# A change to a kernel

A Trainium2 kernel in Tile. Each change is traced through the code before it is run; then its result is given, and at the end why.

## The inputs

The reference program's inputs, by name, type and shape:

~~~text
x: float32 [32, 128, 1024]
ctx_4096: float32 [32, 128, 1024]
mask_Bx1x4096_ff1: float32 [32, 1, 1024]
L0_xattn_W_in: float32 [384, 128]
L0_xattn_b_in: float32 [384]
L0_xattn_W_out: float32 [128, 128]
L0_xattn_b_out: float32 [128]
L1_xattn_W1: float32 [6, 6]
L1_xattn_g1: float32 [6]
L1_xattn_b1: float32 [6]
L1_xattn_W2: float32 [3, 6]
L1_xattn_g2: float32 [3]
L1_xattn_b2: float32 [3]
L1_xattn_W3: float32 [1, 3]
L1_xattn_g3: float32 [1]
L1_xattn_b3: float32 [1]
~~~

## The kernel

This version passes the check below. Parts that the changes do not touch are left out, as marked.

~~~python
import math
from contextlib import ExitStack, contextmanager
import concourse.bass as bass
import concourse.tile as tile
from concourse import mybir
from concourse.masks import make_identity
from concourse._compat import with_exitstack
F32 = mybir.dt.float32
U32 = mybir.dt.uint32
I32 = mybir.dt.int32
BF16 = mybir.dt.bfloat16
F16 = mybir.dt.float16
AF = mybir.ActivationFunctionType
ALU = mybir.AluOpType
AX = mybir.AxisListType
P = 128
HEADS = 8
CHUNK = 64
KNN = 30
EPS = 1e-5
TINY = 1e-20
NEG = -1e9
OFF = 1536.0
# ... lines 24 to 29 stand in the diff
    traced = block.bb.instructions
    last = traced[-1]
    yield
    assert tc.nc.cur_bb is block
    start = next(k for k in reversed(range(len(traced))) if traced[k] is last) + 1
    before = {}
    for i in traced[start:]:
        if i.engine in before:
            tc.add_manual_dep(
                i,
                before[i.engine].name,
                mybir.DependencyInfo(
# ... lines 42 to 45 left out
        before[i.engine] = i
@with_exitstack
def kernel_body(ctx: ExitStack, tc: tile.TileContext, aps: dict, out: bass.AP):
    nc = tc.nc
    x_d, ctx_d, mask_d = aps["x"], aps["ctx_4096"], aps["mask_Bx1x4096_ff1"]
    B, C, T = x_d.shape
    assert C == P and T == 1024
    NJ = T // P
    NH = T // 512
    NCH = T // CHUNK
    E = NJ * KNN
    SL = 32
    DH = C // HEADS
    const = ctx.enter_context(tc.tile_pool(name="const", bufs=1))
    cx_first = const.tile([P, T], F32, tag="cx_first", name="cx_first")
    nc.sync.dma_start(cx_first, ctx_d[0])
    dram = ctx.enter_context(tc.tile_pool(name="dram", bufs=1, space=bass.MemoryType.DRAM))
    ident = const.tile([P, P], F32, tag="ident", name="ident")
# ... lines 64 to 79 stand in the diff
    nc.vector.memset(avg, 1.0 / P)
    ones3 = const.tile([P, P], BF16, tag="ones3", name="ones3")
    nc.vector.memset(ones3, 0.0)
    nc.vector.memset(ones3[0:3, :], 1.0)
    pieces = []
    left = NEG
    for _ in range(3):
        m, e = math.frexp(left)
        piece = math.ldexp(round(m * 256.0), e - 8)
        pieces.append(piece)
        left -= piece
    assert left == 0.0
    neg3 = const.tile([P, 1], F32, tag="neg3", name="neg3")
    nc.gpsimd.memset(neg3, pieces[2])
    for i in (1, 0):
        nc.gpsimd.affine_select(
            out=neg3, in_=neg3, compare_op=ALU.is_ge, fill=pieces[i], base=-1 - i,
            pattern=[[0, 1]], channel_multiplier=1,
        )
    pi = const.tile([P, 4], I32, tag="pi", name="pi")
    nc.gpsimd.iota(pi[:, 0:1], pattern=[[0, 1]], base=0, channel_multiplier=1)
    nc.vector.tensor_scalar(pi[:, 1:2], pi[:, 0:1], 7, None, ALU.bitwise_and)
    nc.vector.tensor_scalar(pi[:, 2:3], pi[:, 0:1], 31, None, ALU.bitwise_and)
    pf = const.tile([P, 8], F32, tag="pf", name="pf")
    nc.vector.tensor_copy(pf[:, 0:3], pi[:, 0:3])
    pcol, lo_p = pf[:, 0:1], pf[:, 3:4]
    nc.vector.tensor_scalar(pf[:, 5:6], pf[:, 2:3], 24.0, None, ALU.is_lt)
# ... lines 107 to 112 stand in the diff
    nc.vector.tensor_scalar(pi[:, 3:4], pi[:, 0:1], 3, None, ALU.logical_shift_right)
    nc.vector.tensor_copy(pf[:, 6:7], pi[:, 3:4])
    for j in range(NJ):
        for n, (col, base) in enumerate(((pf[:, 6:7], OFF + 16 * j), (pcol, 128 * j))):
            nc.vector.tensor_scalar_add(
                own2[:, j, n, :], col.to_broadcast([P, 2]), float(base)
            )
    def column(name, value):
        t = const.tile([P, 1], F32, tag=name, name=name)
        nc.vector.memset(t, value)
        return t
    near8 = column("near8", OFF - 7.0 / 16.0)
    log_less = column("log_less", 5.0 * math.log(2.0))
    least_side = column("least_side", 1e-18)
    nought_up = column("nought_up", 1e-30)
    ident1 = const.tile([P, P], F16, tag="ident1", name="ident1")
    nc.vector.tensor_copy(ident1, ident)
    ident8 = const.tile([P, P], F16, tag="ident8", name="ident8")
    nc.vector.tensor_scalar_mul(ident8, ident, -8.0)
    offs = const.tile([P, 1], F32, tag="offs", name="offs")
    nc.vector.memset(offs, 8.0 * OFF)
    nc.vector.memset(offs[0:SL], -OFF)
    sel = const.tile([P, 4, 3], F32, tag="sel", name="sel")
    nc.gpsimd.memset(sel, 1.0)
    nc.gpsimd.affine_select(
        out=sel, in_=sel, compare_op=ALU.is_ge, fill=0.0, base=0,
        pattern=[[-32, 4], [-8, 3]], channel_multiplier=1,
    )
    nc.gpsimd.affine_select(
        out=sel, in_=sel, compare_op=ALU.is_ge, fill=0.0, base=7,
        pattern=[[32, 4], [8, 3]], channel_multiplier=-1,
    )
    sel2 = sel.rearrange("p e c -> p (e c)")
    win = const.tile([P, 3 * C], F32, tag="win", name="win")
    nc.sync.dma_start(win, aps["W_inT"])
    wout = const.tile([P, C], F32, tag="wout", name="wout")
    nc.sync.dma_start(wout, aps["W_outT"])
    cols = const.tile([P, 5], F32, tag="cols", name="cols")
    b_in = aps["L0_xattn_b_in"]
    for i in range(3):
        nc.sync.dma_start(cols[:, i : i + 1], b_in[i * C : (i + 1) * C].unsqueeze(1))
# ... lines 154 to 161 stand in the diff
        if len(w.shape) == 2:
            w = w.rearrange("a b -> (a b)")
        nc.sync.dma_start(t, w.partition_broadcast(P))
        return t
    w1 = spread("W1", 36).rearrange("p (j f) -> p j f", f=6)
    w2 = spread("W2", 18)
    w3 = spread("W3", 3)
    bn_w = [(spread(f"g{i}", n), spread(f"b{i}", n)) for i, n in ((1, 6), (2, 3), (3, 1))]
    wm = const.tile([P, 6, 1], F32, tag="wm", name="wm")
    nc.vector.tensor_reduce(wm, w1[:, :, 3:6], AX.X, ALU.add)
    nc.vector.tensor_scalar_mul(wm, wm, -1.0 / 3.0)
    we = const.tile([P, 6, 3], F32, tag="we", name="we")
    nc.vector.tensor_add(we, w1[:, :, 0:3], w1[:, :, 3:6])
    nc.vector.tensor_add(we, we, wm.to_broadcast([P, 6, 3]))
    NQ = 40
    NR = P * E // NQ
    assert NR * NQ == P * E and NR % 2 == 0 and NR // 2 <= 512
    def places(name, groups, channels):
        t = const.tile([P, groups, channels, 10], F32, tag=name, name=name)
        nc.gpsimd.memset(t, 0.0)
        nc.gpsimd.affine_select(
            out=t, in_=t, compare_op=ALU.not_equal, fill=1.0, base=0,
            pattern=[[-P // groups, groups], [-10, channels], [-1, 10]], channel_multiplier=1,
        )
        own = const.tile([P, channels], F32, tag=f"{name}_c", name=f"{name}_c")
        nc.vector.tensor_reduce(own, t.rearrange("p r c q -> p c r q"), AX.XY, ALU.add)
        own_q = const.tile([P, 10], F32, tag=f"{name}_q", name=f"{name}_q")
# ... lines 189 to 191 left out
    _, own_n, own_q6 = places("at6", 2, 6)
    own_q = const.tile([P, 4, 10], F32, tag="own_q", name="own_q")
    nc.vector.tensor_reduce(own_q, at3.rearrange("p r c q -> p r q c"), AX.X, ALU.add)
    def of_channel(name, own, w, n):
        t = const.tile(list(w.shape), F32, tag=f"{name}_t", name=f"{name}_t")
        c = const.tile([P, n], F32, tag=name, name=name)
# ... lines 198 to 200 left out
    def matrix(name, own, own_q, w, n, width):
        m = const.tile([P, width], F32, tag=name, name=name)
# ... lines 203 to 210 left out
    kv = const.tile([P, 6, 6], F32, tag="kv", name="kv")
    tot = const.tile([P, 6, 1], F32, tag="tot", name="tot")
# ... lines 213 to 226 left out
    mx3 = const.tile([P, 64], F32, tag="mx3", name="mx3")
    nc.vector.memset(mx3, 0.0)
    nc.vector.tensor_scalar(
        mx3[:, 0:NQ], own_q.rearrange("p r q -> p (r q)"),
        of_channel("mx3_w", own_c, w3.unsqueeze(1), 1), None, ALU.mult,
    )
    avg_c = const.tile([P, 4, 32], F32, tag="avg_c", name="avg_c")
# ... lines 234 to 240 left out
    avg_h = const.tile([P, P], F32, tag="avg_h", name="avg_h")
    nc.gpsimd.memset(avg_h, 0.5 / NQ)
    for last, beyond in ((NQ - 1, 0.0), (63, 0.5 / NQ), (64 + NQ - 1, 0.0)):
        nc.gpsimd.affine_select(
            out=avg_h, in_=avg_h, compare_op=ALU.is_ge, fill=beyond, base=last,
            pattern=[[0, P]], channel_multiplier=-1,
        )
    def root(pool, dst, v, shape, tag):
        rc = pool.tile(shape, F32, tag=f"{tag}_rc", name=f"{tag}_rc")[0 : dst.shape[0]]
        nc.scalar.activation(dst, v, AF.Sqrt)
        nc.vector.reciprocal(rc, dst)
        nc.vector.tensor_mul(rc, rc, v)
        nc.vector.tensor_add(rc, rc, dst)
# ... lines 254 to 260 stand in the diff
        for b in range(B)
    ]
    nb_d = [
        dram.tile([4, 2 * SL, NJ, 32], BF16, tag=f"nb_{b}", name=f"nb_{b}") for b in range(B)
    ]
    st1 = const.tile([P, 6, B, 6], F32, tag="st1", name="st1")
    with ExitStack() as part:
        p1 = part.enter_context(tc.tile_pool(name="p1", bufs=1))
        p2 = part.enter_context(tc.tile_pool(name="p2", bufs=2))
        p3 = part.enter_context(tc.tile_pool(name="p3", bufs=3))
        ps_pd = part.enter_context(tc.tile_pool(name="ps_pd", bufs=2, space=bass.MemoryType.PSUM))
# ... lines 272 to 282 stand in the diff
            for name, rows in (("mb3", mb3s), ("nx3", nx3s)):
                m = p1.tile([P, T], BF16, tag=f"{name}{i}", name=f"{name}{i}")
                nc.gpsimd.memset(m, 0.0)
                rows.append(m)
        def load_ctx(b):
            if b == 0:
                cx = cx_first
            else:
                cx = p2.tile([P, T], F32, tag="cx", name=f"cx_{b}")
                nc.sync.dma_start(cx, ctx_d[b])
            per[b] = dict(cx=cx)
        def load_mask(b):
            mb = p2.tile([P, T], F32, tag="mb", name=f"mb_{b}")
            nc.sync.dma_start(mb, mask_d[b, 0].partition_broadcast(P))
            per[b].update(mb=mb)
        def load_rest(b):
            xb = p2.tile([P, T], F32, tag="xb", name=f"xb_{b}")
            nc.sync.dma_start(xb, x_d[b])
            per[b].update(xb=xb)
        def squares(b):
            cx = per[b]["cx"]
            sq = p1.tile([P, T], F32, tag="sq", name=f"sq_{b}")
# ... lines 305 to 309 left out
            tf = p2.tile([P, 3, NJ], F32, tag="tf", name=f"tf_{b}")
            nc.scalar.copy(tf, pc[:, :, 0:3].rearrange("p j c -> p c j"))
            per[b].update(sq=sq, tf=tf)
        def sum_squares(b):
            sq = per[b]["sq"]
# ... lines 315 to 320 left out
            nf = p1.tile([P, NJ], F32, tag="nf", name=f"nf_{b}")
            nc.scalar.copy(nf, pn)
            per[b].update(nf=nf)
        def split_squares(b):
            nf = per[b]["nf"]
            n3 = p1.tile([P, NJ, 4], BF16, tag="n3", name=f"n3_{b}")
# ... lines 327 to 330 left out
            per[b].update(n3=n3)
        def turn_squares(b):
            n3 = per[b]["n3"]
# ... lines 334 to 336 left out
            nc.scalar.copy(nx3s[b % 2][0:3, :], pt)
        def split_channels(b):
            tp = p2.tile([P, 3, 32], BF16, tag="tp", name=f"tp_{b}", bufs=3)
            tf = per[b]["tf"]
# ... lines 341 to 346 left out
            rel = p2.tile([P, 3, E], F32, tag="rel", name=f"rel_{b}")
            per[b].update(tp=tp, rel=rel)
        def mask_bias(b):
            for h in range(NH):
                sl = slice(h * 512, (h + 1) * 512)
                nc.gpsimd.tensor_scalar(
                    mb3s[b % 2][0:3, sl], per[b]["mb"][0:3, sl], 0.0, neg3[0:3, :],
                    ALU.is_le, ALU.mult,
                )
        def values(b):
            cx = per[b]["cx"]
            vx = vxs[b % 2]
            for g in range(NCH // 8):
                ps = ps_1.tile([P, 8, 4, DH], F32, tag="ps1", name=f"ps_v_{b}_{g}")
                for c in range(8):
                    t0 = (g * 8 + c) * CHUNK
                    for d in range(2):
                        nc.tensor.matmul(
                            ps[d * CHUNK : (d + 1) * CHUNK, c, :, :],
                            cx[:, t0 : t0 + CHUNK],
                            win[:, 2 * C : 3 * C].rearrange(
                                "p (a e f) -> p a e f", e=2, f=DH
                            )[:, :, d, :],
                            start=True,
                            stop=True,
                        )
                for d in range(2):
                    rows = slice(d * CHUNK, (d + 1) * CHUNK)
                    nc.scalar.copy(vx[rows, g * 8 : g * 8 + 8, :, d, :], ps[rows])
        def project(b, h):
            cx = per[b]["cx"]
            sl = slice(h * 512, (h + 1) * 512)
            qT = p2.tile([P, 512], F32, tag="qT", name=f"qT_{b}_{h}")
# ... lines 380 to 393 stand in the diff
            qT, kx = proj[b, h]
            sc = ps_sc.tile([P, HEADS, CHUNK], F32, tag="sc", name=f"sc_{s}")
            for e in range(2):
                te = pr * P + e * CHUNK
                tg = h * 512 + te
                dst = sc[e * CHUNK : (e + 1) * CHUNK, :, :]
                nc.tensor.matmul(
                    dst, qT[:, te : te + CHUNK], kx[:, :, te : te + CHUNK],
                    start=True, stop=False,
                )
                nc.tensor.matmul(
                    dst,
                    ones3[:, 0:CHUNK],
                    mb3s[b % 2][:, tg : tg + CHUNK]
                    .unsqueeze(1)
                    .to_broadcast([P, HEADS, CHUNK]),
# ... lines 410 to 412 left out
            pairs[s] = sc
        def exponents(s):
            sc = pairs[s]
            mx = p2.tile([P, HEADS], F32, tag="mx", name=f"mx_{s}")
            nc.vector.tensor_reduce(mx, sc, AX.X, ALU.max, negate=True)
            pr_t = p2.tile([P, HEADS, CHUNK], F32, tag="pr", name=f"pr_{s}")
            sm = p2.tile([P, HEADS, 1], F32, tag="sm", name=f"sm_{s}")
            for i in range(HEADS):
                nc.scalar.activation(
                    pr_t[:, i, :], sc[:, i, :], AF.Exp, bias=mx[:, i : i + 1],
                    accum_out=sm[:, i, :],
                )
            pairs[s] = (pr_t, sm)
        def normalize(s):
            pr_t, sm = pairs[s]
            nc.vector.reciprocal(sm, sm)
            nc.gpsimd.tensor_mul(pr_t, pr_t, sm.to_broadcast([P, HEADS, CHUNK]))
        def turned(s):
            flat = pairs[s][0].rearrange("p h k -> p (h k)")
# ... lines 432 to 434 left out
            pairs[s] = pt
        def turned_copy(s):
            pts = p2.tile([P, 4, P], F32, tag="pts", name=f"pts_{s}")
            nc.scalar.copy(pts, pairs[s])
            pairs[s] = pts
        def attend(s):
            b, h, pr = s // NJ, s % NJ // 4, s % 4
            pts = pairs.pop(s)
            if pr == 0:
                outs[b, h] = p2.tile([P, 512], F32, tag="ots", name=f"ots_{b}_{h}")
            ot = ps_1.tile([P, P], F32, tag="ps1", name=f"ps_ot_{s}")
            for e in range(2):
                ch = (h * 512 + pr * P) // CHUNK + e
                o0 = e * CHUNK
                for hp in range(4):
                    nc.tensor.matmul(
                        ot[hp * 32 : (hp + 1) * 32, o0 : o0 + CHUNK],
                        vxs[b % 2][:, ch, hp, :, :],
# ... lines 453 to 456 left out
            nc.scalar.activation(
                outs[b, h][:, pr * P : (pr + 1) * P], ot, AF.Identity, bias=bv
            )
        def attended(b, h):
            y = ps_1.tile([P, 512], F32, tag="ps1", name=f"ps_y_{b}_{h}")
            nc.tensor.matmul(y, wout, outs.pop((b, h)), start=True, stop=True)
            ys = p2.tile([P, 512], F32, tag="ys", name=f"ys_{b}_{h}", bufs=1)
            nc.scalar.activation(ys, y, AF.Identity, bias=bo)
            outs[b, h] = ys
        def residual(b, h):
            xb, mb = per[b]["xb"], per[b]["mb"]
            sl = slice(h * 512, (h + 1) * 512)
            ys = outs.pop((b, h))
            nc.gpsimd.tensor_mul(ys, ys, mb[:, sl])
            nc.gpsimd.tensor_add(xb[:, sl], xb[:, sl], ys)
        def moments1(b, h):
            xb = per[b]["xb"]
            if h == 0:
                norms[b] = p2.tile([P, NH, 6], F32, tag="lnst", name=f"lnst_{b}")
            nc.vector.bn_stats(norms[b][:, h, :], xb[:, h * 512 : (h + 1) * 512])
        def norm1(b):
            mv = p2.tile([P, 2], F32, tag="lnmv", name=f"lnmv_{b}")
            nc.vector.bn_aggr(mv, norms[b])
            sd = p2.tile([P, 1], F32, tag="lnsd", name=f"lnsd_{b}")
            nc.gpsimd.tensor_scalar(mv[:, 1:2], mv[:, 1:2], EPS, None, ALU.add)
            norms[b] = (mv, sd)
        def norm_log(b):
            mv, sd = norms[b]
            nc.scalar.activation(sd, mv[:, 1:2], AF.Ln)
        def norm_root(b):
            mv, sd = norms[b]
            nc.scalar.activation(sd, sd, AF.Exp, scale=-0.5)
        def norm_step(b):
            mv, sd = norms[b]
            rc = p2.tile([P, 1], F32, tag="lnrc", name=f"lnrc_{b}")
            nc.gpsimd.tensor_mul(rc, sd, sd)
            nc.gpsimd.tensor_mul(rc, rc, mv[:, 1:2])
            nc.gpsimd.tensor_scalar(rc, rc, -0.5, 1.5, ALU.mult, ALU.add)
            nc.gpsimd.tensor_mul(sd, sd, rc)
            nc.gpsimd.tensor_scalar(mv[:, 0:1], mv[:, 0:1], sd, -1.0, ALU.mult, ALU.mult)
        def norm4(b):
            mv, sd = norms.pop(b)
            r = per[b]["xb"]
            nc.scalar.activation(r, r, AF.Identity, bias=mv[:, 0:1], scale=sd)
            nc.sync.dma_start(x1_d[b], r)
        def transposed(b):
            r = per[b]["xb"]
            xt = p1.tile([P, T], F32, tag="xt", name=f"xt_{b}")
            for g in range(NJ // 4):
                px = ps_1.tile([P, 512], F32, tag="ps1", name=f"ps_x_{b}_{g}")
# ... lines 507 to 512 left out
                nc.scalar.copy(xt[:, g * 512 : (g + 1) * 512], px)
            nc.sync.dma_start(xt_d[b], xt)
        def distances(s):
            b, j = s // NJ, s % NJ
            cx, nx3 = per[b]["cx"], nx3s[b % 2]
            pds = []
            for h in range(NH):
                pd = ps_pd.tile([P, 512], F32, tag="pd", name=f"pd_{s}_{h}")
                sl = slice(h * 512, (h + 1) * 512)
# ... lines 522 to 525 left out
                pds.append(pd)
            near[s] = pds
        def distances_copy(s):
            ds = p2.tile([P, T], F32, tag="ds", name=f"ds_{s}")
            for h, pd in enumerate(near[s]):
                nc.scalar.copy(ds[:, h * 512 : (h + 1) * 512], pd)
            top = p3.tile([P, SL], F32, tag="top", name=f"top_{s}")
            idx = p3.tile([P, SL], U32, tag="idx", name=f"idx_{s}")
            near[s] = (ds, top, idx)
        def eight(s, i):
            ds, top, idx = near[s]
            sl = slice(i * 8, (i + 1) * 8)
            nc.vector.max(top[:, sl], ds)
            nc.vector.max_index(idx[:, sl], top[:, sl], ds)
# ... lines 540 to 552 stand in the diff
            near[s] = pt
        def spread_indices(s):
            b, j = s // NJ, s % NJ
            ht = p3.tile([2 * SL, P], BF16, tag="ht", name=f"ht_{s}")
            nc.scalar.activation(ht, near[s], AF.Identity, bias=offs[0 : 2 * SL, :])
            d = hl_d[b][j]
            nc.sync.dma_start(d, ht)
            nc.sync.dma_start(
                nb_d[b].rearrange("a s j g -> s a j g")[:, :, j, :],
                ht.rearrange("s (a g) -> s a g", a=4),
            )
            hb = p2.tile([P, SL * P], BF16, tag="hb", name=f"hb_{s}")
            nc.sync.dma_start(hb, d[0:SL, :].rearrange("s n -> (s n)").partition_broadcast(P))
            lb = p3.tile([P, 8 * P], BF16, tag="lb", name=f"lb_{s}")
            for e in range(4):
                nc.sync.dma_start(
                    lb[e * 32 : (e + 1) * 32, :],
                    d[SL + e * 8 : SL + (e + 1) * 8, :]
                    .rearrange("s n -> (s n)")
# ... lines 572 to 581 stand in the diff
                for i in range(3):
                    for e in range(4):
                        nc.tensor.matmul(
                            pg[e * 32 : (e + 1) * 32, :],
                            tp[:, i, :],
                            oh[:, e * 1024 + r * 512 : e * 1024 + (r + 1) * 512],
                            start=(i == 0),
                            stop=(i == 2),
# ... lines 590 to 595 stand in the diff
            nc.scalar.activation(lb, lb, AF.Relu, bias=1.0, scale=-1.0)
        def evicted(s):
            lb, pgs = near[s]
            mk = p2.tile([P, 8, P], F32, tag="mk", name=f"mk_{s}")
            for r, pg in enumerate(pgs):
                nc.scalar.copy(
                    mk[:, r * 4 : r * 4 + 4, :].rearrange("p k n -> p (k n)"), pg
                )
            near[s] = (lb, mk)
        def masked(s):
            lb, mk = near[s]
            for r in range(2):
                half = mk[:, r * 4 : r * 4 + 4, :].rearrange("p k n -> p (k n)")
                nc.gpsimd.tensor_mul(half, half, lb[:, r * 512 : (r + 1) * 512])
        def summed(s):
            mk = near[s][1]
            pr = ps_1.tile([P, SL, 3], F32, tag="psr", name=f"ps_r_{s}", bufs=1)
# ... lines 613 to 620 left out
            near[s] = pr
        def found(s):
            got = p2.tile([P, SL, 3], F32, tag="got", name=f"got_{s}")
            nc.scalar.copy(got, near[s])
            near[s] = got
        def relative(s):
            b, j = s // NJ, s % NJ
            got = near.pop(s)
            nc.gpsimd.tensor_sub(
                per[b]["rel"][:, :, j * KNN : (j + 1) * KNN].rearrange("p c k -> p k c"),
                got[:, 0:KNN, :],
                got[:, KNN : KNN + 1, :].to_broadcast([P, KNN, 3]),
            )
        def features(b):
            rel = per[b]["rel"]
            ft = lambda tag: p1.tile([P, 2, E], F32, tag=f"f_{tag}", name=f"f_{tag}_{b}")
            half = lambda tag: p1.tile([P, E], F32, tag=f"h_{tag}", name=f"h_{tag}_{b}")
            V, G = nc.vector, nc.gpsimd if b < B - 1 else nc.vector
            sph = p2.tile([P, 3, E], F32, tag="sph", name=f"sph_{b}")
            sqr = p1.tile([P, 3, E], F32, tag="f_sqr", name=f"f_sqr_{b}")
            nc.scalar.activation(sqr, rel, AF.Square)
            ax, fy, ay = ft("ax"), ft("fy"), ft("ay")
            nc.scalar.activation(ax[:, 1, :], rel[:, 0, :], AF.Abs)
            nc.scalar.copy(fy[:, 0, :], rel[:, 2, :])
            nc.scalar.copy(fy[:, 1, :], rel[:, 1, :])
            nc.scalar.activation(ay, fy, AF.Abs)
# ... lines 647 to 690 stand in the diff
            G.tensor_mul(turn, turn, swap)
            G.tensor_add(t, t, turn)
            yield
            back = half("back")
            G.tensor_scalar(back, t[:, 1, :], -2.0, PI, ALU.mult, ALU.add)
            G.tensor_mul(back, back, left)
            G.tensor_add(t[:, 1, :], t[:, 1, :], back)
# ... lines 698 to 716 stand in the diff
        def do(step):
            for f, args in extras.pop(step, []):
                f(*args)
        def turn(b):
            if b not in feats:
# ... lines 722 to 727 stand in the diff
                plan(t0 - 7, load_ctx, b)
                plan(t0 - 6, load_mask, b)
                plan(t0 + 1, load_rest, b)
                plan(t0 - 6, squares, b)
                plan(t0 - 5.5, sum_squares, b)
                plan(t0 - 5, split_squares, b)
                plan(t0 - 5, split_channels, b)
# ... lines 735 to 742 stand in the diff
                plan(done + 1, residual, b, h)
                plan(done + 2, moments1, b, h)
            plan(t0 + 10.5, norm1, b)
            plan(t0 + 12, norm_log, b)
            plan(t0 + 12.5, norm_root, b)
# ... lines 748 to 758 stand in the diff
                split_indices(s - 1)
            if 0 <= s and s + 1 < S:
                distances(s + 1)
            if past(1):
                turn_indices(s - 1)
# ... lines 764 to 771 stand in the diff
                distances_copy(s + 1)
            if past(1):
                turned_copy(s - 1)
# ... lines 775 to 780 stand in the diff
                found(s - 4)
                relative(s - 4)
            if now:
# ... lines 784 to 790 stand in the diff
            if past(2):
                evicted(s - 2)
            if past(3):
# ... lines 794 to 803 stand in the diff
            squares(0)
            sum_squares(0)
            split_squares(0)
            turn_squares(0)
            distances(0)
            distances_copy(0)
# ... lines 810 to 815 stand in the diff
                step(s)
            assert not extras, extras.keys()
    epool = ctx.enter_context(tc.tile_pool(name="epool", bufs=1))
    Z = epool.tile([P, B, E], F32, tag="Z", name="Z")
    def lrelu(dst, src, a, s, i):
        nc.scalar.activation(
            dst, src, AF.Identity, bias=s[:, i : i + 1], scale=a[:, i : i + 1]
        )
        nc.vector.scalar_tensor_tensor(dst, dst, SLOPE, dst, ALU.mult, ALU.max)
    with ExitStack() as part:
        q1 = part.enter_context(tc.tile_pool(name="q1", bufs=1))
        q2 = part.enter_context(tc.tile_pool(name="q2", bufs=2))
        ps_q = part.enter_context(tc.tile_pool(name="ps_q", bufs=3, space=bass.MemoryType.PSUM))
        small = lambda name, n: q1.tile([P, n], F32, tag=name, name=name)
        def moments(layer, n, stats, rows, mean_of):
            name = f"bn{layer}"
            mv = q1.tile([P, n, 2], F32, tag=f"{name}mv", name=f"{name}mv")
            for i in range(n):
                nc.vector.bn_aggr(mv[0:rows, i, :], stats[0:rows, i, :, :])
# ... lines 835 to 837 left out
            nc.vector.tensor_copy(v[0:rows], mv[0:rows, :, 0])
            nc.tensor.matmul(pm[0:M], mean_of[0:rows], v[0:rows], start=True, stop=True)
            nc.vector.tensor_copy(m[0:M], pm[0:M])
            nc.vector.tensor_sub(v[0:rows], v[0:rows], m[0:rows])
            nc.vector.tensor_mul(v[0:rows], v[0:rows], v[0:rows])
            nc.vector.tensor_add(v[0:rows], v[0:rows], mv[0:rows, :, 1])
            pv = ps_q.tile([P, 2, 512], F32, tag="ps_h", name=f"{name}pv")[:, 0, 0:n]
            nc.tensor.matmul(pv[0:M], mean_of[0:rows], v[0:rows], start=True, stop=True)
# ... lines 846 to 861 left out
        def first():
            m, v = moments(0, 6, st1, P, avg)
            t = q1.tile([P, 6], F32, tag="m1t", name="m1t")
            mean, var = small("m1mean", 1), small("m1var", 1)
            nc.vector.tensor_mul(t[:, 0:3], we_n, m[:, 0:3])
            nc.vector.tensor_reduce(mean, t[:, 0:3], AX.X, ALU.add)
            nc.vector.tensor_mul(t, kv_n, v)
            nc.vector.tensor_reduce(var, t, AX.X, ALU.add)
            nc.vector.tensor_scalar_max(var, var, 0.0)
            return mean, var
        st2 = q1.tile([P, 1, 2 * B, 6], F32, tag="st2", name="st2")
        st3 = q1.tile([P, 1, B, 6], F32, tag="st3", name="st3")
        L2 = q1.tile([P, B, NR], F32, tag="L2", name="L2")
        half = NR // 2
# ... lines 876 to 884 stand in the diff
        TURNS = [(r, (r + w) % 2) for w in range(2) for r in range(4)]
        def first_layer(b):
            x = feat.pop(b)
            pss = [
                ps_q.tile([P, 2, 512], F32, tag="ps_h", name=f"ps_h_{b}_{k}") for k in range(2)
            ]
            for r, i in TURNS:
                rows = slice(32 * r, 32 * r + 30)
                nc.tensor.matmul(
                    pss[r // 2][64 * (r % 2) : 64 * (r % 2) + 64, i, 0:half],
                    mx1[rows], x[rows, i * half : (i + 1) * half], start=True, stop=True,
                )
            hidden[b] = []
            for k, ps in enumerate(pss):
                h = q2.tile([P, NR], F32, tag=f"h{k}", name=f"h_{b}_{k}", bufs=3)
                leaky(h.rearrange("p (i r) -> p i r", i=2), ps[:, :, 0:half], a1, s1)
                hidden[b].append(h)
        def second_layer(b):
            ps = ps_q.tile([P, 2, 512], F32, tag="ps_l", name=f"ps_l_{b}", bufs=1)
            hs = hidden.pop(b)
            for r, i in TURNS:
                rows = slice(64 * (r % 2), 64 * (r % 2) + 64)
                nc.tensor.matmul(
                    ps[32 * r : 32 * r + 32, i, 0:half],
                    mx2[rows], hs[r // 2][rows, i * half : (i + 1) * half],
                    start=True, stop=True,
                )
            nc.scalar.copy(L2[:, b, :].rearrange("p (i r) -> p i r", i=2), ps[:, :, 0:half])
# ... lines 913 to 917 left out
        def third_in(b):
            x = L2[:, b, :]
            leaky(x, x, a2, s2)
        def third_layer(b):
            ps = ps_q.tile([P, 2, 512], F32, tag="ps_h", name=f"ps_z_{b}")[:, 0, :]
            for i in range(2):
                nc.tensor.matmul(
                    ps[i * 64 : (i + 1) * 64, 0:half], mx3,
                    L2[:, b, i * half : (i + 1) * half], start=True, stop=True,
                )
            z = q2.tile([P, half], F32, tag="z", name=f"zz_{b}", bufs=5)
            nc.scalar.copy(z, ps[:, 0:half])
            hidden[b] = z
            rows = z_d[b].rearrange("(q i r) -> i q r", i=2, r=half)
            for i in range(2):
                nc.sync.dma_start(rows[i], z[i * 64 : i * 64 + NQ])
        def by_point(b):
            nc.sync.dma_start(Z[:, b, :], z_d[b].rearrange("(p e) -> p e", e=E))
        def stats3(b):
            nc.vector.bn_stats(st3[:, 0, b, :], hidden.pop(b))
        with written_order(tc):
            for b in range(min(4, B)):
                fetch(b)
            a1, s1 = norm(0, 1, *first(), *bn1_n)
            for b in range(B + 2):
                if b + 4 < B:
                    fetch(b + 4)
                if b < B:
                    first_layer(b)
                if 0 <= b - 1 < B:
# ... lines 948 to 950 left out
            a2, s2 = norm(1, 1, *moments(1, 1, st2, P, avg_c), *bn2_c)
            for b in range(B + 4):
                if b < B:
                    third_in(b)
                if 0 <= b - 2 < B:
                    third_layer(b - 2)
                if 0 <= b - 3 < B:
# ... lines 958 to 961 left out
    r1 = ctx.enter_context(tc.tile_pool(name="r1", bufs=1))
    r2 = ctx.enter_context(tc.tile_pool(name="r2", bufs=2))
    r3 = ctx.enter_context(tc.tile_pool(name="r3", bufs=3))
    ps_s = ctx.enter_context(tc.tile_pool(name="ps_s", bufs=5, space=bass.MemoryType.PSUM))
    ps_a = ctx.enter_context(tc.tile_pool(name="ps_a", bufs=2, space=bass.MemoryType.PSUM))
    ihi = r1.tile([P, 4, 1, 32], BF16, tag="ihi", name="ihi")
    nc.gpsimd.iota(
        ihi, pattern=[[32, 4], [0, 1], [1, 32]], base=0, channel_multiplier=0,
# ... lines 970 to 972 left out
    nc.gpsimd.iota(
        ilo, pattern=[[0, 1], [1, NJ]], base=0, channel_multiplier=0,
# ... lines 975 to 977 left out
    for i in range(2):
        t = r1.tile([P, NJ, SL], F32, tag=f"pad{i}", name=f"pad{i}")
        nc.gpsimd.memset(t, 0.0)
        pads.append(t)
    for i in range(3):
        t = r1.tile([P, 4, 3, 32, NJ], BF16, tag=f"apart{i}", name=f"apart{i}")
        (nc.vector if i else nc.gpsimd).memset(t, 0.0)
        apart.append(t)
    def weights(b):
        hi = r2.tile([P, NJ, 32], BF16, tag="hi", name=f"hi_{b}")
        co = r2.tile([P, NJ, 32], BF16, tag="co", name=f"co_{b}")
        for a in range(4):
            rows = slice(a * 32, (a + 1) * 32)
            nc.sync.dma_start(hi[rows], nb_d[b][a, 0:SL])
            nc.sync.dma_start(co[rows], nb_d[b][a, SL : 2 * SL])
        yield
        eq = r2.tile([P, NJ * 32, NJ], BF16, tag="eq", name=f"eq_{b}")
        nc.vector.tensor_tensor(
# ... lines 996 to 998 left out
            ALU.is_equal,
# ... lines 1000 to 1002 left out
        yield
        zk = z.rearrange("p (j k) -> p j k", k=KNN)
        m = r2.tile([P, NJ, 1], F32, tag="am", name=f"am_{b}")
        nc.vector.tensor_reduce(m, zk, AX.X, ALU.max)
        nc.vector.tensor_sub(zk, zk, m.to_broadcast([P, NJ, KNN]))
        nc.scalar.activation(z, z, AF.Exp)
        yield
# ... lines 1010 to 1012 left out
        nc.vector.tensor_mul(pad[:, :, 0:KNN], zk, m.to_broadcast([P, NJ, KNN]))
# ... lines 1014 to 1016 left out
        for i in range(3):
            yield
            nc.scalar.copy(ap[:, i], at.unsqueeze(2).to_broadcast([P, NJ * 32, NJ]))
# ... lines 1020 to 1023 left out
    def build(t):
        b, j = t // NJ, t % NJ
        if j == 0:
            for _ in weighing.pop(b, weights(b)):
                pass
            held.pop(b - 1, None)
        hi, eq, ap = held[b]
        bc = r3.tile([P, 3, 32, NJ], BF16, tag="bc", name=f"bc_{t}")
        gs = slice(j * 32, (j + 1) * 32)
# ... lines 1033 to 1036 left out
        for a in range(4):
            rows = slice(a * 32, (a + 1) * 32)
            nc.sync.dma_start(bm[rows, a], bc[rows])
        h32 = r3.tile([P, 1, 32, 32], BF16, tag="h32", name=f"h32_{t}")
        nc.scalar.copy(h32[:, 0], hi[:, j, :].unsqueeze(2).to_broadcast([P, 32, 32]))
        yield
        oh = r3.tile([P, 32, 4, 32], BF16, tag="oh", name=f"oh3_{t}")
        nc.vector.tensor_tensor(
            oh.rearrange("p g a i -> p a g i"),
            h32.to_broadcast([P, 4, 32, 32]),
            ihi.to_broadcast([P, 4, 32, 32]),
            ALU.is_equal,
        )
        built[t] = (oh, bm)
# ... lines 1051 to 1056 left out
    def product(b, h):
        xt = loaded[b][1]
        al = sums.pop((b, h)).rearrange("p n (l a) -> p l n a", a=4)
        acc = ps_a.tile([P, 4, 32, 4], F32, tag="acc", name=f"acc_{b}_{h}")
        for l in range(NJ):
# ... lines 1062 to 1068 left out
            if l == NJ - 1:
                closing.append((b, h, acc))
            yield
# ... lines 1072 to 1078 left out
    NT = B * NJ
    for t in range(2):
        for _ in build(t):
# ... lines 1082 to 1084 left out
    for t in range(NT):
        b, j = t // NJ, t % NJ
        h, c = j // 4, j % 4
        if c == 0:
            if t > 0:
                for _ in adding:
                    pass
                adding = product((t - 1) // NJ, (t - 1) % NJ // 4)
            sums[b, h] = r2.tile([P, P, 32], F32, tag="al", name=f"al_{b}_{h}")
        if j == 4 and b + 1 < B:
            loaded[b + 1] = load1(b + 1)
        al = sums[b, h]
        oh, bm = built.pop(t)
        coming = build(t + 2) if t + 2 < NT else iter(())
        if b + 1 < B:
# ... lines 1100 to 1102 left out
        for u in range(2):
            ps = ps_s.tile([P, 16, 32], F32, tag="pss", name=f"pss_{t}_{u}")
            for k in range(16):
                g = u * 16 + k
                for i in range(3):
                    nc.tensor.matmul(
                        ps[:, k, :],
                        oh[:, g].rearrange("p a i -> p (a i)"),
# ... lines 1111 to 1116 left out
            rows = slice(c * 32 + u * 16, c * 32 + u * 16 + 16)
            nc.scalar.copy(
                al[:, rows].rearrange("p n (l a) -> p n l a", a=4),
                ps.rearrange("p n (a l) -> p n l a", a=4),
            )
        while closing:
            finish(*closing.pop())
    for _ in adding:
        pass
    for _ in product(B - 1, NH - 1):
        pass
    while closing:
        finish(*closing.pop())
def kernel(**inputs):
# ... lines 1131 to 1136 left out
    given["W_inT"] = given.pop("L0_xattn_W_in").T
    given["W_outT"] = given.pop("L0_xattn_W_out").T
# ... lines 1139 to 1151 left out
~~~

## The check

Each version is built for the chip and then run in the instruction-level simulator with its race detector on. The run must end, and the outputs must be finite and agree with the reference within bounds. A version can fail by a data race, a semaphore race, a deadlock, NaN or inf, wrong values, a read of memory that it has not written, or a refusal by the build. The simulator fills memory that was never written with NaN and refuses most reads of bytes that still belong to an earlier tile. Tile gives a tile its slot at its first write; tiles of one tag take their slots in the order in which the code first writes them, while other ready work may be reordered; a deadlock over slots is found when the kernel is built.

## Change 1, to the kernel above

~~~diff
--- before.py
+++ after.py
@@ -24,6 +24,7 @@
 SLOPE = 0.2
 GONE = -3.0e38
 PI = math.pi
+LN_EXP = "natural_log_exp_and_others"
 @contextmanager
 def written_order(tc):
     block = tc.nc.cur_bb
@@ -64,16 +65,6 @@
     make_identity(nc, ident)
     identb = const.tile([P, P], BF16, tag="identb", name="identb")
     nc.vector.tensor_copy(identb, ident)
-    hmask = const.tile([P, HEADS], F32, tag="hmask", name="hmask")
-    nc.gpsimd.memset(hmask, 1.0)
-    nc.gpsimd.affine_select(
-        out=hmask, in_=hmask, compare_op=ALU.is_ge, fill=0.0, base=0,
-        pattern=[[-DH, HEADS]], channel_multiplier=1,
-    )
-    nc.gpsimd.affine_select(
-        out=hmask, in_=hmask, compare_op=ALU.is_ge, fill=0.0, base=DH - 1,
-        pattern=[[DH, HEADS]], channel_multiplier=-1,
-    )
     neghalf = const.tile([P, 3], F32, tag="neghalf", name="neghalf")
     nc.vector.memset(neghalf, -0.5)
     avg = const.tile([P, P], F32, tag="avg", name="avg")
@@ -107,6 +98,8 @@
     nc.vector.tensor_scalar_add(lo_p, pf[:, 1:2], 1.0)
     nc.vector.tensor_mul(lo_p, lo_p, pf[:, 5:6])
     nc.vector.tensor_scalar_add(lo_p, lo_p, -1.0)
+    less_p = const.tile([P, 1], F32, tag="less_p", name="less_p")
+    nc.vector.tensor_scalar_mul(less_p, pcol, -1.0)
     less_lo = const.tile([P, 1], F32, tag="less_lo", name="less_lo")
     nc.vector.tensor_scalar_mul(less_lo, lo_p, -1.0)
     own2 = const.tile([P, NJ, 2, 2], F16, tag="own2", name="own2")
@@ -154,8 +147,6 @@
     nc.sync.dma_start(cols[:, 3:4], aps["L0_xattn_b_out"].unsqueeze(1))
     nc.vector.tensor_scalar_mul(cols[:, 4:5], cols[:, 0:1], 1.0 / math.sqrt(DH))
     bk, bv, bo, bq = cols[:, 1:2], cols[:, 2:3], cols[:, 3:4], cols[:, 4:5]
-    bkm = const.tile([P, HEADS], F32, tag="bkm", name="bkm")
-    nc.vector.tensor_scalar(bkm, hmask, bk, None, ALU.mult)
     def spread(name, n):
         t = const.tile([P, n], F32, tag=name, name=name)
         w = aps[f"L1_xattn_{name}"]
@@ -254,7 +245,7 @@
         nc.vector.tensor_scalar_mul(dst, rc, 0.5)
     x1_d = [dram.tile([P, T], F32, tag=f"x1_{b}", name=f"x1_{b}") for b in range(B)]
     xt_d = [dram.tile([P, T], F32, tag=f"xt_{b}", name=f"xt_{b}") for b in range(B)]
-    sph_d = [dram.tile([3, P * E], F32, tag=f"sph_{b}", name=f"sph_{b}") for b in range(B)]
+    sph_d = [dram.tile([P, NR], F32, tag=f"sph_{b}", name=f"sph_{b}") for b in range(B)]
     z_d = [dram.tile([P * E], F32, tag=f"z_{b}", name=f"z_{b}") for b in range(B)]
     hl_d = [
         [dram.tile([2 * SL, P], BF16, tag=f"hl_{b}_{j}", name=f"hl_{b}_{j}") for j in range(NJ)]
@@ -272,11 +263,16 @@
         ps_sc = part.enter_context(tc.tile_pool(name="ps_sc", bufs=1, space=bass.MemoryType.PSUM))
         ps_g = part.enter_context(tc.tile_pool(name="ps_g", bufs=2, space=bass.MemoryType.PSUM))
         ps_1 = part.enter_context(tc.tile_pool(name="ps_1", bufs=2, space=bass.MemoryType.PSUM))
-        vxs, mb3s, nx3s, wts = [], [], [], []
+        vxs, kxs, mb3s, nx3s, wts = [], [], [], [], []
+        for j in range(NJ):
+            w = p1.tile([P, 3, SL], F16, tag=f"wt{j}", name=f"wt{j}")
+            nc.gpsimd.memset(w[:, 0, :], 0.0)
+            nc.gpsimd.tensor_copy(w[:, 1:3, KNN:SL], own2[:, j])
+            wts.append(w)
         for i in range(2):
-            w = p1.tile([P, 3, SL], F16, tag=f"wt{i}", name=f"wt{i}")
-            nc.gpsimd.memset(w[:, 0, :], 0.0)
-            wts.append(w)
+            k = p1.tile([P, HEADS, 512], F32, tag=f"kx{i}", name=f"kx{i}")
+            nc.vector.memset(k, 0.0)
+            kxs.append(k)
             v = p1.tile([P, NCH, 4, 2, DH], F32, tag=f"vx{i}", name=f"vx{i}")
             nc.gpsimd.memset(v, 0.0)
             vxs.append(v)
@@ -380,14 +376,17 @@
             ps = ps_1.tile([P, 512], F32, tag="ps1", name=f"ps_q_{b}_{h}")
             nc.tensor.matmul(ps, win[:, 0:C], cx[:, sl], start=True, stop=True)
             nc.scalar.activation(qT, ps, AF.Identity, bias=bq, scale=1.0 / math.sqrt(DH))
-            kx = p2.tile([P, HEADS, 512], F32, tag="kx", name=f"kx_{b}_{h}")
+            kT = p2.tile([P, 512], F32, tag="kT", name=f"kT_{b}_{h}", bufs=1)
             ps = ps_1.tile([P, 512], F32, tag="ps1", name=f"ps_k_{b}_{h}")
             nc.tensor.matmul(ps, win[:, C : 2 * C], cx[:, sl], start=True, stop=True)
+            nc.scalar.activation(kT, ps, AF.Identity, bias=bk)
+            proj[b, h] = (qT, kT)
+        def by_head(b, h):
+            qT, kT = proj[b, h]
+            kx = kxs[h]
             for i in range(HEADS):
-                nc.scalar.activation(
-                    kx[:, i, :], ps, AF.Identity,
-                    bias=bkm[:, i : i + 1], scale=hmask[:, i : i + 1],
-                )
+                rows = slice(i * DH, (i + 1) * DH)
+                nc.sync.dma_start(kx[rows, i, :], kT[rows])
             proj[b, h] = (qT, kx)
         def scores(s):
             b, h, pr = s // NJ, s % NJ // 4, s % 4
@@ -540,13 +539,12 @@
             if i < 3:
                 nc.vector.match_replace(ds, top[:, sl], ds, GONE)
         def split_indices(s):
-            idx = near[s][2]
-            wt = wts[s % 2]
+            idx = near[s][2][:, 0:KNN]
+            wt = wts[s % NJ][:, :, 0:KNN]
             nc.scalar.copy(wt[:, 2, :], idx)
             nc.scalar.activation(wt[:, 1, :], idx, AF.Identity, bias=near8, scale=1.0 / 8.0)
-            nc.scalar.copy(wt[:, 1:3, KNN:SL], own2[:, s % NJ])
         def turn_indices(s):
-            wt = wts[s % 2].rearrange("p a s -> p (a s)")
+            wt = wts[s % NJ].rearrange("p a s -> p (a s)")
             pt = ps_1.tile([2 * SL, P], F32, tag="ps1", name=f"ps_hl_{s}")
             nc.tensor.matmul(pt, wt[:, SL : 3 * SL], ident1, start=True, stop=False)
             nc.tensor.matmul(pt, wt[:, 0 : 2 * SL], ident8, start=False, stop=True)
@@ -572,10 +570,16 @@
                     .partition_broadcast(32),
                 )
             near[s] = (hb, lb)
+        def last_onehot(s):
+            rest = near[s][0][:, 3 * 8 * P :]
+            nc.scalar.activation(rest, rest, AF.Abs, bias=less_p)
+            nc.scalar.activation(rest, rest, AF.Relu, bias=1.0, scale=-1.0)
         def onehot(s):
             oh, lb = near[s]
             tp = per[s // NJ]["tp"]
-            nc.vector.tensor_scalar(oh, oh, pcol, None, ALU.is_equal)
+            first = oh[:, 0 : 3 * 8 * P]
+            nc.vector.tensor_scalar(first, first, pcol, None, ALU.is_equal)
+            gates[s] = oh
             pgs = []
             for r in range(2):
                 pg = ps_g.tile([P, 512], F32, tag="g", name=f"ps_g_{s}_{r}")
@@ -590,6 +594,9 @@
                         )
                 pgs.append(pg)
             near[s] = (lb, pgs)
+        def gate(s):
+            passed = p2.tile([1, 1], BF16, tag="passed", name=f"passed_{s}")
+            nc.gpsimd.tensor_copy(passed, gates.pop(s)[0:1, 0:1])
         def lows(s):
             lb = near[s][1]
             nc.scalar.activation(lb, lb, AF.Abs, bias=less_lo)
@@ -647,44 +654,51 @@
             s2 = ft("s2")
             G.tensor_add(s2[:, 1, :], sqr[:, 0, :], sqr[:, 1, :])
             G.tensor_add(s2[:, 0, :], s2[:, 1, :], sqr[:, 2, :])
+            yield
             vv, inv = ft("vv"), ft("inv")
             G.tensor_scalar(vv, s2, TINY, None, ALU.max)
-            yield
             left = half("left")
+            G.tensor_scalar(left, rel[:, 0, :], 0.0, None, ALU.is_lt)
+            yield
+            G.tensor_scalar(s2, s2, TINY, None, ALU.is_ge)
+            yield
             nc.scalar.activation(inv, vv, AF.Ln, scale=1024.0)
-            G.tensor_scalar(left, rel[:, 0, :], 0.0, None, ALU.is_lt)
-            G.tensor_scalar(s2, s2, TINY, None, ALU.is_ge)
             yield
             nc.scalar.activation(inv, inv, AF.Exp, scale=-0.5, bias=log_less)
             rr, d = ft("rr"), ft("d")
             G.tensor_mul(rr, vv, inv)
             G.tensor_mul(d, rr, rr)
+            yield
             G.tensor_sub(d, vv, d)
-            yield
             G.tensor_mul(d, d, inv)
+            yield
             G.tensor_scalar(d, d, 0.5, None, ALU.mult)
             G.tensor_add(sph[:, 0, :], d[:, 0, :], rr[:, 0, :])
             G.tensor_add(ax[:, 0, :], d[:, 1, :], rr[:, 1, :])
             yield
+            nc.scalar.activation(fy, fy, AF.Sign, scale=1e20, bias=nought_up)
+            yield
             big, least, inv = ft("vv"), ft("rr"), ft("inv")
             V.scalar_tensor_tensor(big, ay, 0.0, ax, ALU.max, ALU.max)
             V.scalar_tensor_tensor(least, ay, -GONE, ax, ALU.min, ALU.min)
-            nc.scalar.activation(fy, fy, AF.Sign, scale=1e20, bias=nought_up)
-            nc.scalar.activation(inv, big, AF.Ln, bias=least_side)
             swap = ft("d")
             G.tensor_sub(swap, ay, ax)
             G.tensor_scalar(swap, swap, 0.0, None, ALU.is_gt)
             yield
+            nc.scalar.activation(inv, big, AF.Ln, bias=least_side)
+            yield
             nc.scalar.activation(inv, inv, AF.Exp, scale=-1.0)
             t, e = ft("ay"), ft("ax")
             G.tensor_mul(t, least, inv)
-            yield
             G.tensor_mul(e, t, big)
+            yield
             G.tensor_sub(e, least, e)
             G.tensor_mul(e, e, inv)
-            yield
             G.tensor_add(t, t, e)
+            yield
+            yield
             nc.scalar.activation(t, t, AF.Arctan)
+            nc.scalar.preload_act_table_set(LN_EXP)
             yield
             turn = ft("vv")
             G.tensor_scalar(turn, t, -2.0, PI / 2, ALU.mult, ALU.add)
@@ -698,19 +712,24 @@
             G.tensor_mul(t, t, fy)
             yield
             G.tensor_mul(sph[:, 1:3, :], t, s2)
-            nc.sync.dma_start(sph_d[b].rearrange("c (p e) -> p c e", e=E), sph)
+            for r in range(4):
+                rows = sph_d[b][32 * r : 32 * r + 30].rearrange("(c q) n -> c (q n)", c=3)
+                nc.sync.dma_start(
+                    rows.rearrange("c (p e) -> p c e", e=E), sph[32 * r : 32 * r + 32]
+                )
             sums = []
             for i, (u, v) in enumerate(PAIRS):
                 s = p1.tile([P, E], F32, tag=f"h_s{i}", name=f"h_s{i}_{b}")
                 G.tensor_add(s, sph[:, u, :], sph[:, v, :])
                 sums.append(s)
             yield
+            yield
             for c in range(3):
                 V.bn_stats(st1[:, c, b, :], sph[:, c, :])
             yield
             for i, s in enumerate(sums):
                 V.bn_stats(st1[:, 3 + i, b, :], s)
-        per, proj, pairs, outs, norms, near, feats = {}, {}, {}, {}, {}, {}, {}
+        per, proj, pairs, outs, norms, near, feats, gates = {}, {}, {}, {}, {}, {}, {}, {}
         extras = {}
         def plan(step, f, *args):
             extras.setdefault(step, []).append((f, args))
@@ -722,6 +741,7 @@
                 feats[b] = features(b)
             next(feats[b], None)
         S = B * NJ
+        TURNS = 20
         for b in range(B):
             t0 = b * NJ
             if b > 0:
@@ -735,8 +755,10 @@
                 plan(t0 - 4.5, turn_squares, b)
                 plan(t0 - 4, mask_bias, b)
                 plan(t0 - 3, project, b, 0)
+                plan(t0 - 2.5, by_head, b, 0)
                 plan(t0 - 2, values, b)
             plan(t0 + 1, project, b, 1)
+            plan(t0 + 1.5, by_head, b, 1)
             for h in range(NH):
                 done = t0 + 4 * h + 4
                 plan(done, attended, b, h)
@@ -748,11 +770,13 @@
             plan(t0 + 12.5, norm_step, b)
             plan(t0 + 13.5, norm4, b)
             plan(t0 + 14, transposed, b)
-            for i in range(13):
-                plan(t0 + 11.5 + i / 2, turn, b)
+            for i in range(TURNS):
+                plan(t0 + 11 + (i if b < B - 1 else i // 2) / 2, turn, b)
         def step(s):
             now = 0 <= s < S
             past = lambda lag: 0 <= s - lag < S
+            if past(2):
+                last_onehot(s - 2)
             if now and s > 0:
                 exponents(s)
             if past(1):
@@ -764,8 +788,6 @@
                 spread_indices(s - 1)
             if now:
                 eight(s, 0)
-            if past(3):
-                masked(s - 3)
             if past(1):
                 turned(s - 1)
             if 0 <= s and s + 1 < S:
@@ -775,6 +797,9 @@
             if past(2):
                 lows(s - 2)
                 onehot(s - 2)
+                gate(s - 2)
+            if past(3):
+                masked(s - 3)
             if past(1):
                 attend(s - 1)
             if past(4):
@@ -784,7 +809,6 @@
                 eight(s, 1)
                 if s == 0:
                     exponents(s)
-                normalize(s)
             do(s - 0.5)
             if s + 1 < S and s >= 0:
                 scores(s + 1)
@@ -794,10 +818,12 @@
                 summed(s - 3)
             if now:
                 eight(s, 2)
+                normalize(s)
             do(s)
             if now:
                 eight(s, 3)
         with written_order(tc):
+            nc.scalar.preload_act_table_set(LN_EXP)
             load_ctx(0)
             load_mask(0)
             load_rest(0)
@@ -810,6 +836,7 @@
             split_channels(0)
             mask_bias(0)
             project(0, 0)
+            by_head(0, 0)
             scores(0)
             values(0)
             for s in range(S + 11):
@@ -876,9 +903,7 @@
         feat, hidden, second_ps = {}, {}, {}
         def fetch(b):
             feat[b] = q2.tile([P, NR], F32, tag="F", name=f"F_{b}", bufs=6)
-            parts = sph_d[b].rearrange("c (r q n) -> r c q n", r=4, q=10)
-            for r in range(4):
-                nc.sync.dma_start(feat[b][32 * r : 32 * r + 30], parts[r])
+            nc.sync.dma_start(feat[b], sph_d[b])
         def leaky(h, src, a, s):
             nc.scalar.activation(h, src, AF.Identity, bias=s, scale=a)
             nc.vector.scalar_tensor_tensor(h, h, SLOPE, h, ALU.mult, ALU.max)
~~~

### Trace

1. The diff, hunk by hunk.
- `LN_EXP` is a table-set name, preloaded on ScalarE in two places, once at the start and once per batch in `features`.
- `hmask` and `bkm` go, `less_p` comes.
- `sph_d[b]` changes from `[3, P * E]` to `[P, NR]` in DRAM.
- `wts` grows from 2 to 8 tiles; `kxs` are two zeroed `[P, HEADS, 512]` tiles in `p1`.
- `project` writes `kT` (`bufs=1`); `by_head` copies it by DMA into `kxs[h]`.
- `split_indices` and `turn_indices` use `wts[s % NJ]`, `split_indices` only columns `0:KNN`.
- `last_onehot` makes the last quarter of `hb` on ScalarE; `onehot` makes the first three quarters; `gate` reads one element.
- `features` moves yields and instructions and writes `sph_d` in four DMAs.
- The plan gains `by_head` and `TURNS = 20`; `masked` and `normalize` move.
- `fetch` becomes one DMA of the whole `sph_d[b]`.

2. `wts`. Plane 0 is written by `memset(w[:, 0, :], 0.0)`. Columns 30 and 31 of planes 1 and 2 are written once from `own2[:, j]`, shape `[P, 2, 2]`, matching `w[:, 1:3, KNN:SL]`. `own2` is filled before `p1` opens. Trip s writes columns 0 to 29 of `wts[s % 8]`. Trips 0, 8 and 16 share `wts[0]`, and all need `own2[:, 0]`. Every byte that `turn_indices` reads has a writer.

3. `kxs` values. `DH = 16`. For i = 0, 3 and 7 the DMA copies partitions 0:16, 48:64 and 112:128 of `kT` into plane i. The rest of each plane stays zero from `nc.vector.memset(k, 0.0)`. The old code computed `ps * hmask + bk * hmask`, which is `ps + bk` on the head's 16 rows and zero elsewhere. The new result is equal. Both sides are SBUF and F32, so the SP queue needs no cast.

4. `kxs` reuse. Is a half overwritten before its last reader? `do(s - 0.5)` runs inside `step(s)`, before `scores(s + 1)`.
- `by_head(b, 0)` at key `t0 - 2.5` runs in `step(t0 - 2)`. The last reader of the old `kxs[0]` is `scores(t0 - 5)` in `step(t0 - 6)`. The first new reader is `scores(t0)` in `step(t0 - 1)`.
- `by_head(b, 1)` at key `t0 + 1.5` runs in `step(t0 + 2)`. The last old reader is `scores(t0 - 1)` in `step(t0 - 2)`; the first new one is `scores(t0 + 4)` in `step(t0 + 3)`.
- `kT` has one slot: `project(b, 0)` in `step(t0 - 3)`, read in `step(t0 - 2)`, next written in `step(t0 + 1)`. Each read precedes the next write in code order, so no slot cycle forms.
- Space: `kx` took 2 × 16 KiB, `kxs` take the same; `kT` adds 2 KiB and six more `wt` tiles about 192 bytes each.

5. The one-hot. `hb` is `[P, 4096]`; `3 * 8 * P = 3072`. `spread_indices(s - 2)` ran in `step(s - 1)`, so at the head of `step(s)` `near[s - 2][0]` is `hb`. `Abs(x - p)` then `Relu(1 - |x - p|)` gives 1 at x = p and 0 for other integers, exact in bf16 for values up to 128. `first` covers columns 0:3072, `rest` 3072:4096, with no overlap, and the matmuls read e = 0 to 3 after both. `less_p` is written from `pcol` after `pf[:, 0:3]` is filled. `gate` reads `oh[0:1, 0:1]` in SBUF, legal for GpSimd. `hb` has two slots: `hb_{s-1}` is written in `step(s)` into the slot of `hb_{s-3}`, whose readers, `gate` included, were all issued in `step(s - 1)`. That closes it.

6. Moved calls. `masked(s - 3)` still follows `evicted` of the step before and precedes `summed(s - 3)`. `normalize(s)` still follows `exponents(s)` and precedes `turned(s)` in `step(s + 1)`. The data order holds.

7. `features` turns. The diff shows one yield after the `s2` adds, then yields before and after `is_ge`, after `Ln`, after `d`, after `d * inv`, after `ax`, after `Sign`, after `swap`, after the second `Ln`, after `e`, two before `Arctan`, one after it: 14. Then one after `turn`, one before `sph[:, 1:3, :]`, two after `sums`, one between the `bn_stats` groups: 19. Nineteen yields need 20 calls, and `TURNS = 20`. Any yield among unprinted context lines would not be counted here. Keys run from `t0 + 11` to `t0 + 20.5`; the last batch ends at `t0 + 15.5`, and batch B - 2 at `S + 4.5`, both inside `range(S + 11)`. Batch b + 1 starts at `t0 + 19`, so four turns overlap. Those late turns read `f_s2`, `f_ay` and `f_fy`, each with one slot. At key `t0 + 19` batch b's turn is planned first: it is call 17, which runs `G.tensor_mul(sph[:, 1:3, :], t, s2)`. `G.tensor_mul(t, t, fy)` ran in call 16. Batch b + 1 writes those tags only afterwards, so the slots are free in time.

8. `sph_d`, the writes. `E = 8 * 30 = 240`, `NR = 128 * 240 / 40 = 768`, and the tile is `[128, 768]` F32. The line is `rows = sph_d[b][32 * r : 32 * r + 30]`.
- r = 0 writes rows 0 to 29; r = 1 rows 32 to 61; r = 2 rows 64 to 93; r = 3 rows 96 to 125.
- Each channel holds 10 × 768 = 7680 = 32 × 240 elements, so the rearranges fit. Channel c, row q of block r holds what `parts[r]` held before.
- Rows 30, 31, 62, 63, 94, 95, 126 and 127 are in no destination. That is 8 × 3072 = 24576 bytes per batch.

9. `sph_d`, the read. `nc.sync.dma_start(feat[b], sph_d[b])` reads all 128 rows. Who writes those eight rows under the name `sph_{b}`? The tile comes from `dram.tile(...)` with no memset, and the four DMAs of step 8 are its only printed writers. The removed loop read only `parts[r]`, 30 rows each, all written. So `fetch(0)`, the first call of the second part, reads 24576 bytes that were never written, on every schedule.

10. Where do those bytes go? They land in `feat[b]` partitions 30, 31, 62 and so on. `first_layer` reads `rows = slice(32 * r, 32 * r + 30)` only, and `feat.pop(b)` ends the tile's use. The NaN fill therefore reaches no matmul and no output. The values stay right, and the only fault left is the read itself. The check lists a read of memory the kernel has not written as a failure. Whether a DMA whose source is partly unwritten DRAM is refused, or only carries NaN along, the Trainium skill does not say.

11. Weighing. Steps 2 to 7 found a writer and an order for every new access, with the turn count exact at 20. `preload_act_table_set` names a shipped set holding `exp` and `ln`, and no printed line shows the build objecting. The one certain irregularity is the whole-tile DMA in `fetch`, which touches eight unwritten rows for each batch. It ranks first, since nothing earlier was found. The forecast is a failure at `fetch(0)` for a read of unwritten memory; a pass remains possible if the copy is tolerated, because the slice `32 * r + 30` keeps the NaN out of all arithmetic.

Verdict before the run: it reads memory that it has not written, or goes out of bounds (chance of passing: 36 in 100).

### Result

The version produced NaN or inf.

~~~text
NonfiniteError: sph_0_321 has 6144 nan elements, 6.25%
~~~

## Trying a fix

Step 9 found it. The 6144 NaN elements of `sph_0` are its eight unwritten rows times 768 columns, 6.25% of 128 rows. A repair must write those rows for every batch; narrowing `fetch` would undo its single DMA, so zeros come from never-written parts of `kxs`.

~~~diff
--- before.py
+++ after.py
@@ -274,4 +274,9 @@
             nc.vector.memset(k, 0.0)
             kxs.append(k)
+            for b in range(B):
+                nc.sync.dma_start(
+                    sph_d[b].rearrange("(r q) n -> q r n", q=32)[30 + i],
+                    k.rearrange("p h n -> p (h n)")[P - 4 : P, 0:NR],
+                )
             v = p1.tile([P, NCH, 4, 2, DH], F32, tag=f"vx{i}", name=f"vx{i}")
             nc.gpsimd.memset(v, 0.0)
~~~

For i = 0 and 1 the DMAs fill rows 30 and 31 of each block, so all 128 rows are finite before `fetch`. The source is partitions 124 to 127 of planes 0 and 1; `by_head` writes those partitions only in plane 7. No space is added. The risks are two extra DMAs for each batch, the strided DRAM pattern, and a race or value fault that the NaN stop hid. Chance of passing: 77 in 100.

The patched version passed the check.

The pass confirms that the check objected to the eight rows without a writer; the patched version was not run on a chip. The patch satisfies the check and nothing more: by the code, no computed value depends on those rows with or without it. "never-written parts of `kxs`" is false: `nc.vector.memset(k, 0.0)` writes them, and it is `by_head` that leaves them alone. No computed value changes, and the single load stays, at the price of two small DMAs per batch. Narrowing `fetch` to the written rows is another place to mend, which no run tested.

## Why change 1 failed

The rule that decides the case comes from the check: a DMA that reads never-written float32 memory of a DRAM tile, which holds the NaN fill, fails, even where no arithmetic uses it. Before the change the loop over `parts[r]` moved written data only. By the code only the checker objects: `first_layer` reads `slice(32 * r, 32 * r + 30)`, so the stray rows reach no matmul (not run on a chip).

The trace in hindsight. Steps 8 and 9 decided it, and both hold. The result settles the doubt left open in steps 10 and 11: the unwritten rows are not tolerated, and they are reported as NaN in the DRAM tile. The message names no instruction, so that `fetch(0)` met them first rests on the code. Step 7 allowed for unprinted lines of `features`, but the page and the diff together print all of them, and the count of 19 yields holds. Step 7 is wrong in one detail: the four overlapping turns, calls 17 to 20, read `f_s2` and `f_ay` but not `f_fy`, whose last read is in call 16, as the step itself says further on. Its conclusion about the slots stands. The trace named no second fault. The patched version keeps `TURNS = 20`, `kxs`, `wts` and `gate`, so the check accepts them.

To carry over. When several partial DMA loads from a DRAM tile are merged into one whole-tile load of a padded layout, list the rows that the stores write and confirm that the padding rows have a writer before the load.
